# A change to a kernel

A Trainium2 kernel in raw Bass. Each change is traced through the code before it is run; then its result is given, and at the end why.

## The inputs

From the reference program:

~~~python
kernel_name = 'mk_vit_tower_cls_d1_tok_img768_r4_82a4fe'
~~~

The reference program's inputs, by name, type and shape:

~~~text
x: float32 [128, 3, 64, 64]
cls_tok: float32 [1, 1, 192]
L0_tok_W: float32 [192, 768]
L0_tok_b: float32 [192]
L0_tok_pos: float32 [1, 16, 192]
L0_attn_w_qkv: float32 [576, 192]
L0_attn_w_proj: float32 [192, 192]
L0_attn_b_proj: float32 [192]
L0_ffn_f_know: float32 [128, 192, 128]
L0_ffn_r_know: float32 [128, 128, 192]
L0_ffn_W_fk: float32 [192, 64]
L0_ffn_b_fk: float32 [64]
L0_ffn_W_rk: float32 [192, 64]
L0_ffn_b_rk: float32 [64]
L0_ffn_emb_fk: float32 [128, 64]
L0_ffn_emb_rk: float32 [128, 64]
~~~

## The kernel

This version passes the check below. Parts that the changes do not touch are left out, as marked.

~~~python
import concourse.bass as bass
from concourse import mybir
from contextlib import ExitStack
B, NPOS, D = 128, 17, 192
IMGS = 7
P = IMGS * NPOS
NT = -(-B // IMGS)
KC = 6
HC = D // 2
NH, DH = 12, 16
NN, R, DS, K = 128, 128, 64, 4
BS = 64
NBLK = -(-(NT * P * K // BS + NN) // 8) * 8
ITS = NBLK // 4
ROWS = NBLK * BS
MAXB = -(-NT * P // BS)
CI, CM, CO, CU, CE, CB, CT, CP, CN = 0, 128, 247, 375, 503, 505, 505 + NBLK, 505 + NBLK + MAXB, 506 + NBLK + MAXB
NC = CN + 128
def constants(np):
    c = np.zeros((128, NC), np.float32)
    p = np.arange(128)
    c[:, CI:CI + 128] = np.eye(128)
    c[:, CM:CM + P] = (p[:, None] // NPOS) == (np.arange(P)[None] // NPOS)
    c[:, CO:CO + 128] = p[None]
    c[:, CU:CU + 128] = p[:, None] < p[None]
    c[:, CE] = (p // DH) % 2 == 0
    c[:, CE + 1] = (p // DH) % 2 == 1
    c[:, CB:CB + NBLK] = np.arange(NBLK)[None]
    c[:, CT:CT + MAXB] = BS * np.arange(MAXB)[None]
    c[:, CP] = ROWS + p
    c[:, CN:CN + 128] = p[:, None] <= p[None]
    return c
def vit_block(nc, xt_d, wt_d, bias_d, wqkv_d, wproj_d, bproj_d, wmid_d, bmid_d, emb_d, f_d, r_d, const_d, out_d):
    f32, bf16, i32, u32 = mybir.dt.float32, mybir.dt.bfloat16, mybir.dt.int32, mybir.dt.uint32
    ALU, ACT, AX = mybir.AluOpType, mybir.ActivationFunctionType, mybir.AxisListType
    ds = bass.ds
    ctx = ExitStack()
    with ctx:
        def sb(name, shape, dt=f32):
            return ctx.enter_context(nc.sbuf_tensor(name, shape, dt))
        def ps(name):
            return ctx.enter_context(nc.psum_tensor(name, [128, 512], f32))
        def sem(name):
            return ctx.enter_context(nc.semaphore(name))
        xs_d = nc.dram_tensor("xs", [ROWS, D], f32, kind="Internal").ap()
        ys_d = nc.dram_tensor("ys", [ROWS, R], f32, kind="Internal").ap()
        hs_d = nc.dram_tensor("hs", [ROWS, R], f32, kind="Internal").ap()
        zs_d = nc.dram_tensor("zs", [ROWS, D], f32, kind="Internal").ap()
        W = sb("W", [128, NN * 2 * R])
        CST = sb("CST", [128, NC])
        H = sb("H", [P, NT, D])
        X2 = sb("X2", [P, NT, D])
        M = sb("M", [P, NT, 2 * NN], bf16)
        MWORK = sb("MWORK", [128, (NT + 1) * NN])
        MPRE = MWORK[0:P, :].bitcast(bf16).rearrange("p (t n) -> p t n", n=2 * NN)
        XB = MWORK[:, 0:4 * D].rearrange("p (j a d) -> p j a d", j=2, a=2)
        YB = MWORK[0:BS, 4 * D:12 * D].rearrange("p (j b d) -> p j b d", j=2, b=4)
        TOPA = sb("TOPA", [P, NT, 2, K])
        IDXF = sb("IDXF", [P, NT, 2 * K])
        ZS = sb("ZS", [P, NT, 2])
        WTS = sb("WTS", [P, NT, 2, K])
        WSUM = sb("WSUM", [P, NT, 2])
        SLOTS = sb("SLOTS", [P, NT, 2 * K], i32)
        BASE = sb("BASE", [P, 2 * NN])
        RB = sb("RB", [P, 2 * NN])
        SLF = sb("SLF", [P, 2 * K])
        IDST = sb("IDST", [128, 2, K], i32)
        IDS2 = sb("IDS2", [128, 2, K], i32)
        XSTG = sb("XSTG", [128, 2, D])
        G = sb("G", [128, 2, K, D])
        ZERO = G[:].rearrange("p j k d -> p (j k d)")
        XBT = sb("XBT", [128, 2, 512])
        JUNK = XBT[0:P].rearrange("p j (k n) -> p (j k) n", n=NN)
        NB = sb("NB", [128, 2], bf16)
        NBF = sb("NBF", [128, 2])
        NBR = sb("NBR", [128, 2, 128], bf16)
        END = sb("END", [128, 2])
        GE = sb("GE", [128, 2, NBLK], bf16)
        ETF = sb("ETF", [1, 2, NBLK])
        ETAB = sb("ETAB", [1, 2, NBLK], i32)
        UB = sb("UB", [128, 128], bf16)
        UIB = sb("UIB", [128, 128], bf16)
        ONES = sb("ONES", [128, 128], bf16)
        THR = sb("THR", [128, MAXB])
        TICK = sb("TICK", [128, 5])
        used = [NN * R]
        def front(parts, shape, dt=f32):
            n = 1
            for s in shape:
                n *= s
            words = (n + 1) // 2 if dt == bf16 else n
            a = W[0:parts, used[0]:used[0] + words]
            used[0] += words + words % 2
            assert used[0] <= NN * 2 * R
            if dt != f32:
                a = a.bitcast(dt)
            names = "abcde"[:len(shape)]
            if len(shape) > 1:
                a = a.rearrange(f"p ({' '.join(names)}) -> p {' '.join(names)}", **dict(zip(names[1:], shape[1:])))
            return a
        XT = front(128, [2, KC, P])
        WT = front(128, [KC, D])
        WQKV = front(HC, [2, 3 * D])
        WPROJ = front(HC, [2, D])
        WMID = front(HC, [2, 2 * DS])
        BMID = front(128, [2])
        EMB = front(128, [2 * DS])
        ESQ = front(128, [2 * DS])
        ENS = front(128, [6, 2])
        EBD = front(128, [2 * NN])
        BIASE = front(P, [2, D])
        BPROJ = front(P, [D])
        LNC = front(P, [4])
        Y = front(P, [2, D])
        X2P = front(P, [2, D])
        YT = front(HC, [2, 2, P])
        Q = front(HC, [2, 2, 2, P])
        KT = front(HC, [2, 2, P])
        EX = front(HC, [4, P])
        RX = front(HC, [6, P])
        V17 = front(P, [2, NH, DH + 1])
        SM = front(P, [3, 2, 2, P])
        O = front(P, [2, D])
        RD = front(P, [NH])
        OT = front(HC, [2, 2, P])
        X2T = front(HC, [2, 2, P])
        MID = front(128, [2, P])
        L = front(P, [2, 2 * NN])
        EJ = front(P, [2, NN])
        ST = front(P, [2, 6])
        MV = front(P, [4, 2])
        RS = front(P, [4, 6])
        TOPP = front(P, [2, 2, 8])
        IDXP = front(P, [2, 2, 8], u32)
        IDXS = front(P, [2, 2 * K])
        NM = front(P, [2, 2])
        O8 = front(P, [2 * K, NN], bf16)
        A4 = front(P, [2, 2, NN], bf16)
        ID = CST[:, CI:CI + 128]
        IMASK = CST[0:P, CM:CM + P]
        IOTA = CST[0:P, CO:CO + NN]
        PB = [ps(f"PB{i}") for i in range(8)]
        PE_PROJ, PE_MID, PE_E = PB[0][0:P, 0:D], PB[1][:, 0:P], PB[4][0:P, 0:D]
        PE_YT = PB[3][0:HC, 0:2 * P].rearrange("p (c t) -> p c t", c=2)
        PE_X2T = PB[3][0:HC, 2 * P:4 * P].rearrange("p (c t) -> p c t", c=2)
        PE_QK = PB[2][0:HC, 0:4 * P].rearrange("p (c t) -> p c t", c=4)
        PE_S = [PB[3 + r][0:P, 0:4 * P].rearrange("p (c e t) -> p c e t", c=2, e=2) for r in range(3)]
        PE_V = PB[6][0:P, 0:D]
        PE_O = PB[6][0:P, 0:NH * (DH + 1)].rearrange("p (h d) -> p h d", h=NH)
        PE_OT = PB[5][0:HC, 0:2 * P].rearrange("p (c t) -> p c t", c=2)
        PE_L = PB[7][0:P, 0:2 * NN]
        names = """met0 met1 met2 met3 loaded consts_in zeros_set misc_set eb_sq eb_sum eb_sqrt eb_n1 eb_n2 eb_n3 eb_n4 eb_n5 eb_norm eb_T eb_ready
            x_in0 x_in1 emb_done emb_evac st1 stats1 rs1a rs1b rs1c rs1d rs1e rs1f rstd1 y_ready yT_done yT_evac qk_done act_qk qk_ready
            v_done v_ready s_done s_masked o_done o_rec o_normed oT_done oT_evac hb_ready proj_done h2_ready st2 stats2
            rs2a rs2b rs2c rs2d rs2e rs2f rstd2 x2_ready x2_kept x2T_done x2T_evac mid_done mid_evac log_done log_evac max_done idx_done
            topk_done idx_kept negmax z_done o8_done a4_done m_ready mpre_ready
            zeroed f_in f_in_upper r_in cnt_done nb_cmp nb_ready nbr_ready base_done base_ready end_ready ge_ready etab_done etf_ready etab_ready
            w1 w2 w3 w4 w5 w6 weights_ready
            rank_done rb_ready slf_ready slots_ready idst_ready xstg_ready
            scat0 scat1 gidx_ready gath0 gath1 comb1 comb2 comb3 hstg_ready ridx_ready rscat0 rscat1
            g2idx_ready g2a0 g2a1 comb21 comb22 comb23 comb24 out_ready out_stored""".split()
        S = {n: sem(n) for n in names}
        class Stage:
            def __init__(self, n):
                self.rows_in = [sem(f"{n}_rows_in{i}") for i in range(2)]
                self.rows_T, self.rows_T_evac = sem(f"{n}_rows_T"), sem(f"{n}_rows_T_evac")
                self.mm_done, self.mm_evac = sem(f"{n}_mm_done"), sem(f"{n}_mm_evac")
                self.stored = [sem(f"{n}_stored{i}") for i in range(2)]
        FEAT, REST = Stage("feat"), Stage("rest")
        block = ctx.enter_context(nc.Block())
        def need(eng, s, val):
            if not isinstance(val, int) or val > 0:
                eng.wait_ge(S[s] if isinstance(s, str) else s, val)
        def apart(eng):
            eng.wait_ge(S["consts_in"], 16)
        def tile_loop(eng, body, first, last, head, tail):
            assert (last + 1 - tail - first - head) % 2 == 0 and (first + head) % 2 == 0
            for i in range(first, first + head):
                body(i, i % 2)
            with eng.Fori(0, (last + 1 - tail - first - head) // 2) as u:
                body(u * 2 + (first + head), 0)
                body(u * 2 + (first + head + 1), 1)
            for i in range(last + 1 - tail, last + 1):
                body(i, i % 2)
        def front_loop(eng, body):
            tile_loop(eng, body, 0, NT + 2, 4, 4)
        def on(i, s):
            return not isinstance(i, int) or 0 <= i - s < NT
        def pair_sem(i, j):
            return 8 * (i - j) + 16
        @block.sync
        def _(sp):
            sp.dma_start(CST[:], const_d).then_inc(S["consts_in"], 16)
            for dst, src in ((WT, wt_d), (BIASE, bias_d), (WQKV, wqkv_d), (EMB, emb_d),
                             (BMID[:, 0:1], bmid_d), (WPROJ, wproj_d), (BPROJ, bproj_d), (WMID, wmid_d)):
                sp.dma_start(dst, src).then_inc(S["loaded"], 16)
            def load_x(i, j):
                need(sp, "emb_done", i - 1)
                sp.dma_start(XT[:, j], xt_d[ds(i, 1)].rearrange("a p c t -> (a p) c t")).then_inc(S[f"x_in{j}"], 16)
            tile_loop(sp, load_x, 0, NT - 1, 2, 1)
            sp.wait_ge(S["m_ready"], NT)
            sp.wait_ge(S["z_done"], NT)
            sp.wait_ge(S["topk_done"], NT)
            sp.wait_ge(S["negmax"], NT)
            for q in (2, 3):
                sp.dma_start(W[0:HC, q * 8192:(q + 1) * 8192], f_d[:, q * 8192:(q + 1) * 8192]).then_inc(S["f_in_upper"], 16)
            def experts(st, src, dst, n):
                def rows(i):
                    return src[ds(i * 4 * BS, 4 * BS)].rearrange("(a p) d -> p a d", p=128)
                def load(i, j):
                    sp.dma_start(XB[:, j, :, 0:n[0]], rows(i)).then_inc(st.rows_in[j], 16)
                load(0, 0)
                load(1, 1)
                def step(i, j):
                    if not isinstance(i, int) or i + 2 < ITS:
                        need(sp, st.rows_T, i + 1)
                        load(i + 2, j)
                    need(sp, st.mm_evac, i + 1)
                    sp.dma_start(dst[ds(i * 4 * BS, 4 * BS)].rearrange("(b p) d -> p b d", p=BS),
                                 YB[:, j, :, 0:n[1]]).then_inc(st.stored[j], 16)
# ... lines 221 to 230 left out
            def store(i, j):
                need(sp, "out_ready", i + 1)
                sp.dma_start(out_d[ds(i, 1)].rearrange("a t d -> (a t) d"),
                             H[:, ds(i, 1)].rearrange("p a d -> p (a d)")).then_inc(S["out_stored"], 16)
            tile_loop(sp, store, 0, NT - 1, 2, 1)
            sp.wait_ge(S["out_stored"], 16 * NT)
        @block.tensor
        def _(pe):
# ... lines 239 to 241 left out
            pe.wait_ge(S["eb_norm"], 1)
            tr(PB[7][:, 0:128], ESQ, ID).then_inc(S["eb_T"], 1)
            def step(i, j):
                a, b, c, ja, jb, jc = i - 1, i - 2, i - 3, 1 - j, j, 1 - j
                if on(i, 2):
                    need(pe, "v_ready", b + 1)
                    need(pe, "o_normed", b)
                    for r in range(3):
                        need(pe, "s_masked", 3 * b + r + 1)
                        for cc in range(2):
                            for e in range(2):
                                h = 6 * cc + 2 * r + e
                                last = mm(PE_O[:, h], SM[:, r, cc, e], V17[:, jb, h], start=True, stop=True)
                    last.then_inc(S["o_done"], 1)
                if on(i, 3):
                    need(pe, "x2_ready", c + 1)
                    need(pe, "x2T_evac", c)
                    if on(i, 1):
                        need(pe, "yT_evac", a)
                    for cc in range(2):
                        last = tr(PE_X2T[:, cc], X2P[:, jc, cc * HC:(cc + 1) * HC], ID[0:P, 0:P])
                    last.then_inc(S["x2T_done"], 1)
                if on(i, 1):
                    need(pe, "y_ready", a + 1)
                    need(pe, "yT_evac", a)
                    need(pe, "s_masked", 3 * (a - 1) + 1)
                    for cc in range(2):
                        last = tr(PE_YT[:, cc], Y[:, ja, cc * HC:(cc + 1) * HC], ID[0:P, 0:P])
                    last.then_inc(S["yT_done"], 1)
                if on(i, 0):
                    need(pe, S[f"x_in{j}"], pair_sem(i, j))
                    need(pe, "emb_evac", i)
                    need(pe, "s_masked", 3 * (i - 2) + 2)
                    for k in range(KC):
                        last = mm(PE_E, XT[:, j, k], WT[:, k], start=(k == 0), stop=(k == KC - 1))
                    last.then_inc(S["emb_done"], 1)
                if on(i, 2):
                    need(pe, "o_normed", b + 1)
                    need(pe, "oT_evac", b)
                    for cc in range(2):
                        last = tr(PE_OT[:, cc], O[:, jb, cc * HC:(cc + 1) * HC], ID[0:P, 0:P])
                    last.then_inc(S["oT_done"], 1)
                if on(i, 3):
                    need(pe, "x2T_evac", c + 1)
                    need(pe, "mid_evac", c)
                    for cc in range(2):
                        last = mm(PE_MID, WMID[:, cc], X2T[:, jc, cc], start=(cc == 0), stop=(cc == 1))
                    last.then_inc(S["mid_done"], 1)
                if on(i, 1):
                    need(pe, "yT_evac", a + 1)
                    need(pe, "act_qk", a)
                    for m in range(4):
                        for cc in range(2):
                            last = mm(PE_QK[:, m], WQKV[:, cc, m * HC:(m + 1) * HC], YT[:, ja, cc], start=(cc == 0), stop=(cc == 1))
                    last.then_inc(S["qk_done"], 1)
                if on(i, 2):
                    need(pe, "oT_evac", b + 1)
                    need(pe, "h2_ready", b)
                    for cc in range(2):
                        last = mm(PE_PROJ, OT[:, jb, cc], WPROJ[:, cc], start=(cc == 0), stop=(cc == 1))
                    last.then_inc(S["proj_done"], 1)
                if on(i, 1):
                    need(pe, "v_ready", a)
                    for cc in range(2):
                        last = mm(PE_V, YT[:, ja, cc], WQKV[:, cc, 2 * D:3 * D], start=(cc == 0), stop=(cc == 1))
                    last.then_inc(S["v_done"], 1)
                if on(i, 3):
                    need(pe, "mid_evac", c + 1)
                    need(pe, "log_evac", c)
                    if isinstance(c, int) and c == 0:
                        pe.wait_ge(S["eb_ready"], 1)
                    mm(PE_L, MID[:, jc], EBD, start=True, stop=True).then_inc(S["log_done"], 1)
                if on(i, 1):
                    need(pe, "qk_ready", a + 1)
                    if on(i, 0):
                        need(pe, "emb_evac", i + 1)
                    for r in range(3):
                        need(pe, "s_masked", 3 * (a - 1) + r + 1)
                        for cc in range(2):
                            last = mm(PE_S[r][:, cc], KT[32 * r:32 * r + 32, ja, cc], Q[32 * r:32 * r + 32, ja, cc], start=True, stop=True)
                        last.then_inc(S["s_done"], 1)
            front_loop(pe, step)
            pe.wait_ge(S["mpre_ready"], NT)
            pe.wait_ge(S["misc_set"], 1)
            for q in range(2):
# ... lines 327 to 342 left out
            def experts(st, q, na, m, n, wcol):
# ... lines 344 to 349 left out
                            last = tr(PB[j][0:m, t * 128:(t + 1) * 128], XB[:, j, a, cc * m:(cc + 1) * m], ID)
                    last.then_inc(st.rows_T, 1)
                def product(i, j):
                    e = [pe.value_load(ETAB[0:1, q, ds(i * 4 + b, 1)], min_val=0, max_val=(NN - 1) * wcol) for b in range(4)]
                    need(pe, st.rows_T_evac, i + 1)
                    need(pe, st.mm_evac, i - 1)
                    for b in range(4):
                        o = PB[2 + 2 * j + b // 2][0:BS, (b % 2) * n:(b % 2) * n + n]
                        for cc in range(na):
                            col = ((b // 2) * na + cc) * 128 + (b % 2) * BS
                            last = mm(o, XBT[0:m, j, col:col + BS], W[0:m, ds(e[b] + cc * n, n)], start=(cc == 0), stop=(cc == na - 1))
                    last.then_inc(st.mm_done, 1)
                turn(0, 0)
                def step(i, j):
                    if not isinstance(i, int) or i + 1 < ITS:
                        turn(i + 1, 1 - j)
                    product(i, j)
# ... lines 367 to 374 left out
        def _(act):
            A = nc.scalar.activation
# ... lines 377 to 380 left out
            def step(i, j):
                a, b, c, ja, jb, jc = i - 1, i - 2, i - 3, 1 - j, j, 1 - j
                if on(i, 3):
                    need(act, "x2T_done", c + 1)
                    if on(i, 1):
                        need(act, "yT_done", a + 1)
                    need(act, "mid_done", c - 1)
                    nc.scalar.copy(X2T[:, jc], PE_X2T).then_inc(S["x2T_evac"], 1)
                if on(i, 1):
                    need(act, "yT_done", a + 1)
                    need(act, "v_done", a - 1)
                    nc.scalar.copy(YT[:, ja], PE_YT).then_inc(S["yT_evac"], 1)
                if on(i, 2):
                    need(act, "oT_done", b + 1)
                    need(act, "proj_done", b - 1)
                    nc.scalar.copy(OT[:, jb], PE_OT).then_inc(S["oT_evac"], 1)
                if on(i, 3):
                    need(act, "mid_done", c + 1)
                    need(act, "log_done", c - 1)
                    A(MID[:, jc], PE_MID, ACT.Identity, bias=BMID[:, 0:1]).then_inc(S["mid_evac"], 1)
                if on(i, 1):
                    need(act, "qk_done", a + 1)
                    need(act, "qk_ready", a)
                    A(EX, PE_QK, ACT.Exp)
                    A(RX[:, 0:2], PE_QK[:, 0:2], ACT.Relu, scale=CST[0:HC, CE:CE + 1])
                    A(RX[:, 2:4], PE_QK[:, 0:2], ACT.Relu, scale=CST[0:HC, CE + 1:CE + 2])
                    A(RX[:, 4:6], PE_QK[:, 2:4], ACT.Relu).then_inc(S["act_qk"], 1)
                    need(act, "v_done", a + 1)
                    need(act, "o_done", a - 1)
                    if isinstance(a, int) and a == 0:
                        act.wait_ge(S["misc_set"], 1)
                    nc.scalar.copy(V17[:, ja, :, 0:DH], PE_V.rearrange("p (h d) -> p h d", h=NH)).then_inc(S["v_ready"], 1)
                if on(i, 3):
                    need(act, "log_done", c + 1)
                    need(act, "idx_done", c - 1)
                    nc.scalar.copy(L[:, jc], PE_L).then_inc(S["log_evac"], 1)
                    need(act, "negmax", c + 1)
                    need(act, "z_done", c)
                    for q in range(2):
                        last = A(EJ[:, q], L[:, jc, q * NN:(q + 1) * NN], ACT.Exp, bias=NM[:, jc, q:q + 1],
                                 accum_out=ZS[:, ds(c, 1), q:q + 1].rearrange("p a q -> p (a q)"))
                    last.then_inc(S["z_done"], 1)
# ... lines 423 to 433 left out
                def step(i, j):
                    need(act, st.rows_T, i + 1)
                    need(act, st.mm_done, i - 1)
                    nc.scalar.copy(XBT[0:m, j, 0:w], PB[j][0:m, 0:w]).then_inc(st.rows_T_evac, 1)
# ... lines 438 to 441 left out
        def _(dve):
            V = nc.vector
# ... lines 444 to 447 left out
            V.memset(LNC[:, 2:3], 1.5)
            V.memset(XSTG[:], 0.0)
            V.memset(TICK[:], 0.0)
            V.memset(V17[:, :, :, DH:DH + 1], 1.0)
            V.memset(MPRE[:, 0], 0.0)
            dve.wait_ge(S["loaded"], 8 * 16)
            dve.wait_ge(S["consts_in"], 16)
# ... lines 455 to 481 left out
            V.tensor_copy(EBD[0:DS, 0:NN], PB[7][0:DS, 0:NN])
            V.tensor_copy(EBD[DS:128, NN:2 * NN], PB[7][DS:128, 0:NN]).then_inc(S["eb_ready"], 1)
            dve.wait_ge(S["misc_set"], 1)
            def row(buf, t):
                return buf[:, ds(t, 1)].rearrange("p a d -> p (a d)")
            def step(i, j):
                a, b, c, ja, jb, jc = i - 1, i - 2, i - 3, 1 - j, j, 1 - j
                if on(i, 2):
                    need(dve, "o_done", b + 1)
                    V.reciprocal(RD, PE_O[:, :, DH]).then_inc(S["o_rec"], 1)
                    need(dve, "o_rec", b + 1)
                    need(dve, "oT_done", b - 1)
                    V.tensor_tensor(O[:, jb].rearrange("p (h d) -> p h d", h=NH), PE_O[:, :, 0:DH],
                                    RD.rearrange("p (h o) -> p h o", o=1).broadcast_to([P, NH, DH]), ALU.mult).then_inc(S["o_normed"], 1)
                if on(i, 0):
                    need(dve, "emb_done", i + 1)
                    V.tensor_tensor(row(H, i), PE_E, BIASE[:, 0], ALU.add).then_inc(S["emb_evac"], 1)
                    apart(dve)
                    need(dve, "emb_evac", i + 1)
                    apart(dve)
                    V.bn_stats(ST[:, 0], row(H, i)).then_inc(S["st1"], 1)
                    apart(dve)
                    need(dve, "st1", i + 1)
                    apart(dve)
                    V.bn_aggr(MV[:, j], ST[:, 0]).then_inc(S["stats1"], 1)
                if on(i, 1):
                    need(dve, "act_qk", a + 1)
                    for e in range(2):
                        V.scalar_tensor_tensor(Q[:, ja, :, e], EX[:, 0:2], CST[0:HC, CE + e:CE + e + 1], RX[:, 2 * e:2 * e + 2],
                                               ALU.min, ALU.add)
                    V.scalar_tensor_tensor(KT[:, ja], EX[:, 2:4], 1.0, RX[:, 4:6], ALU.min, ALU.add).then_inc(S["qk_ready"], 1)
                if on(i, 0):
                    need(dve, "rstd1", i + 1)
                    need(dve, "yT_done", i - 1)
                    V.tensor_scalar(Y[:, j], row(H, i), MV[:, j, 0:1], RS[:, j, 5:6], ALU.subtract, ALU.mult).then_inc(S["y_ready"], 1)
                if on(i, 2):
                    need(dve, "proj_done", b + 1)
                    need(dve, "hb_ready", b + 1)
                    V.tensor_tensor(row(H, b), PE_PROJ, row(H, b), ALU.add).then_inc(S["h2_ready"], 1)
                    apart(dve)
                    need(dve, "h2_ready", b + 1)
                    apart(dve)
                    V.bn_stats(ST[:, 1], row(H, b)).then_inc(S["st2"], 1)
                    apart(dve)
                    need(dve, "st2", b + 1)
                    apart(dve)
                    V.bn_aggr(MV[:, 2 + jb], ST[:, 1]).then_inc(S["stats2"], 1)
                if on(i, 3):
                    apart(dve)
                    need(dve, "log_evac", c + 1)
                    apart(dve)
                    for q in range(2):
                        last = V.max(TOPP[:, jc, q], L[:, jc, q * NN:(q + 1) * NN])
                    last.then_inc(S["max_done"], 1)
                    need(dve, "max_done", c + 1)
                    V.tensor_scalar(NM[:, jc], TOPP[:, jc, :, 0], -1.0, None, ALU.mult).then_inc(S["negmax"], 1)
                    for q in range(2):
                        last = V.max_index(IDXP[:, jc, q], TOPP[:, jc, q], L[:, jc, q * NN:(q + 1) * NN])
                    last.then_inc(S["idx_done"], 1)
                    V.tensor_copy(TOPA[:, ds(c, 1)].rearrange("p a q k -> p (a q) k"), TOPP[:, jc, :, 0:K])
                    need(dve, "idx_done", c + 1)
                    need(dve, "m_ready", c - 1)
                    need(dve, "idx_kept", c - 1)
                    V.tensor_copy(IDXS[:, jc].rearrange("p (q k) -> p q k", q=2), IDXP[:, jc, :, 0:K]).then_inc(S["topk_done"], 1)
                if on(i, 2):
                    need(dve, "rstd2", b + 1)
                    need(dve, "x2T_done", b - 1)
                    need(dve, "x2_kept", b - 1)
                    V.tensor_scalar(X2P[:, jb], row(H, b), MV[:, 2 + jb, 0:1], RS[:, 2 + jb, 5:6], ALU.subtract, ALU.mult).then_inc(S["x2_ready"], 1)
                if on(i, 1):
                    need(dve, "o_done", a)
                    for r in range(3):
                        need(dve, "s_done", 3 * a + r + 1)
                        V.tensor_tensor(SM[:, r].rearrange("p c e t -> p (c e) t"), PE_S[r].rearrange("p c e t -> p (c e) t"),
                                        IMASK.rearrange("p (o t) -> p o t", o=1).broadcast_to([P, 4, P]), ALU.mult).then_inc(S["s_masked"], 1)
            front_loop(dve, step)
            dve.wait_ge(S["cnt_done"], 1)
            for q in range(2):
# ... lines 560 to 600 left out
            def over_k(t):
                return t[:].rearrange("p t (q o) -> p t q o", o=1).broadcast_to([P, NT, 2, K])
# ... lines 603 to 612 left out
                def step(i, j):
                    need(dve, st.mm_done, i + 1)
                    if not isinstance(i, int) or i >= 2:
                        dve.wait_ge(st.stored[j], 8 * (i - j))
                    for u in range(2):
                        last = V.tensor_copy(YB[:, j, 2 * u:2 * u + 2, 0:n],
                                             PB[2 + 2 * j + u][0:BS, 0:2 * n].rearrange("p (b n) -> p b n", b=2))
                    last.then_inc(st.mm_evac, 1)
# ... lines 621 to 623 left out
            def idx1(i, j):
                if not isinstance(i, int) or i >= 2:
                    dve.wait_ge(S[f"gath{j}"], 32 * (i - j))
                V.tensor_copy(IDST[0:P, j], SLOTS[:, ds(i, 1), 0:K].rearrange("p a k -> p (a k)")).then_inc(S["gidx_ready"], 1)
            def idx_h(i, j):
                if not isinstance(i, int) or i >= 2:
                    dve.wait_ge(S[f"rscat{j}"], 32 * (i - j))
                V.tensor_copy(IDS2[0:P, j], SLOTS[:, ds(i, 1), K:2 * K].rearrange("p a k -> p (a k)")).then_inc(S["ridx_ready"], 1)
            def weight(i, q, k):
                return WTS[:, ds(i, 1), q, k:k + 1].rearrange("p a k -> p (a k)")
# ... lines 634 to 652 left out
            def idx2(i, j):
                if not isinstance(i, int) or i >= 2:
                    dve.wait_ge(S[f"g2a{j}"], 32 * (i - j))
                V.tensor_copy(IDST[0:P, j], SLOTS[:, ds(i, 1), K:2 * K].rearrange("p a k -> p (a k)")).then_inc(S["g2idx_ready"], 1)
# ... lines 657 to 670 left out
        def _(pool):
            GP = nc.gpsimd
# ... lines 673 to 682 left out
                def c(k):
                    return RS[:, r, k:k + 1]
# ... lines 685 to 697 left out
            def step(i, j):
                a, b, c, ja, jb, jc = i - 1, i - 2, i - 3, 1 - j, j, 1 - j
                if on(i, 0):
                    need(pool, "stats1", i + 1)
                    need(pool, "y_ready", i - 1)
                    rstd(j, j, "rs1", i)
                if on(i, 1):
                    need(pool, "y_ready", a + 1)
                    h = H[:, ds(a, 1)].rearrange("p a d -> p (a d)")
                    GP.tensor_tensor(h, h, BPROJ, ALU.add).then_inc(S["hb_ready"], 1)
                if on(i, 2):
                    need(pool, "stats2", b + 1)
                    need(pool, "x2_ready", b - 1)
                    rstd(2 + jb, 2 + jb, "rs2", b)
                    need(pool, "x2_ready", b + 1)
                    GP.tensor_copy(X2[:, ds(b, 1)].rearrange("p a d -> p (a d)"), X2P[:, jb]).then_inc(S["x2_kept"], 1)
                if on(i, 3):
                    need(pool, "topk_done", c + 1)
                    GP.tensor_copy(IDXF[:, ds(c, 1)].rearrange("p a k -> p (a k)"), IDXS[:, jc]).then_inc(S["idx_kept"], 1)
                    for k in range(2 * K):
                        last = GP.tensor_scalar(O8[:, k], IOTA, IDXS[:, jc, k:k + 1], None, ALU.is_equal)
                    last.then_inc(S["o8_done"], 1)
                    need(pool, "o8_done", c + 1)
                    o8 = O8.rearrange("p (q u v) n -> p q u v n", q=2, u=2)
                    for q in range(2):
                        last = GP.tensor_tensor(A4[:, q], o8[:, q, 0], o8[:, q, 1], ALU.add)
                    last.then_inc(S["a4_done"], 1)
                    need(pool, "a4_done", c + 1)
                    m = M[:, ds(c, 1)].rearrange("p a (q n) -> p (a q) n", q=2)
                    GP.tensor_tensor(m, A4[:, :, 0], A4[:, :, 1], ALU.add).then_inc(S["m_ready"], 1)
                    need(pool, "m_ready", c + 1)
                    need(pool, "mpre_ready", c)
                    GP.tensor_tensor(MPRE[:, ds(c + 1, 1)].rearrange("p a n -> p (a n)"), MPRE[:, ds(c, 1)].rearrange("p a n -> p (a n)"),
                                     M[:, ds(c, 1)].rearrange("p a n -> p (a n)"), ALU.add).then_inc(S["mpre_ready"], 1)
            front_loop(pool, step)
            def meet(site, i):
                need(pool, f"met{site}", i)
                GP.tensor_tensor(TICK[:, site:site + 1], TICK[:, 4:5], TICK[:, 4:5], ALU.add).then_inc(S[f"met{site}"], 1)
            def off(ids, j, k):
                return bass.IndirectOffsetOnAxis(ap=ids[:, j, k:k + 1], axis=0)
# ... lines 738 to 776 left out
def kernel(x, cls_tok, L0_tok_W, L0_tok_b, L0_tok_pos, L0_attn_w_qkv, L0_attn_w_proj, L0_attn_b_proj, L0_ffn_f_know,
# ... lines 778 to 787 left out
    def halves(w):
        return w.reshape(2, HC, -1).transpose(1, 0, 2)
    bias = np.zeros((IMGS, NPOS, 2, D), np.float32)
# ... lines 791 to 809 left out
    args = [nc.dram_tensor(k, v.shape, mybir.dt.from_np(v.dtype), kind="ExternalInput").ap() for k, v in arrays.items()]
    out = nc.dram_tensor("out", [NT, P, D], mybir.dt.float32, kind="ExternalOutput").ap()
# ... lines 812 to 815 left out
~~~

## The check

Each version is built for the chip and then run in the instruction-level simulator with its race detector on. The run must end, and the outputs must be finite and agree with the reference within bounds. A version can fail by a data race, a semaphore race, a deadlock, NaN or inf, wrong values, a read of memory that it has not written, or a refusal by the build. The simulator fills memory that was never written with NaN and refuses most reads of bytes that still belong to an earlier tile.

## Change 1, to the kernel above

~~~diff
--- before.py
+++ after.py
@@ -14,8 +14,8 @@
 ITS = NBLK // 4
 ROWS = NBLK * BS
 MAXB = -(-NT * P // BS)
-CI, CM, CO, CU, CE, CB, CT, CP, CN = 0, 128, 247, 375, 503, 505, 505 + NBLK, 505 + NBLK + MAXB, 506 + NBLK + MAXB
-NC = CN + 128
+CI, CM, CO, CU, CE, CB, CT, CP, CN, CG = 0, 128, 247, 375, 503, 505, 505 + NBLK, 505 + NBLK + MAXB, 506 + NBLK + MAXB, 634 + NBLK + MAXB
+NC = CG + 96
 def constants(np):
     c = np.zeros((128, NC), np.float32)
     p = np.arange(128)
@@ -29,6 +29,7 @@
     c[:, CT:CT + MAXB] = BS * np.arange(MAXB)[None]
     c[:, CP] = ROWS + p
     c[:, CN:CN + 128] = p[:, None] <= p[None]
+    c[:, CG:CG + 96] = (p[:, None] // DH) == (np.arange(96)[None] // DH)
     return c
 def vit_block(nc, xt_d, wt_d, bias_d, wqkv_d, wproj_d, bproj_d, wmid_d, bmid_d, emb_d, f_d, r_d, const_d, out_d):
     f32, bf16, i32, u32 = mybir.dt.float32, mybir.dt.bfloat16, mybir.dt.int32, mybir.dt.uint32
@@ -118,10 +119,11 @@
         KT = front(HC, [2, 2, P])
         EX = front(HC, [4, P])
         RX = front(HC, [6, P])
-        V17 = front(P, [2, NH, DH + 1])
+        V32 = front(P, [2, NH, 2 * DH])
+        KS = front(HC, [2, IMGS])
+        QKS = front(HC, [2, P])
         SM = front(P, [3, 2, 2, P])
-        O = front(P, [2, D])
-        RD = front(P, [NH])
+        RD = front(HC, [2, P])
         OT = front(HC, [2, 2, P])
         X2T = front(HC, [2, 2, P])
         MID = front(128, [2, P])
@@ -134,8 +136,7 @@
         IDXP = front(P, [2, 2, 8], u32)
         IDXS = front(P, [2, 2 * K])
         NM = front(P, [2, 2])
-        O8 = front(P, [2 * K, NN], bf16)
-        A4 = front(P, [2, 2, NN], bf16)
+        MP = front(P, [2, NN], bf16)
         ID = CST[:, CI:CI + 128]
         IMASK = CST[0:P, CM:CM + P]
         IOTA = CST[0:P, CO:CO + NN]
@@ -146,14 +147,14 @@
         PE_QK = PB[2][0:HC, 0:4 * P].rearrange("p (c t) -> p c t", c=4)
         PE_S = [PB[3 + r][0:P, 0:4 * P].rearrange("p (c e t) -> p c e t", c=2, e=2) for r in range(3)]
         PE_V = PB[6][0:P, 0:D]
-        PE_O = PB[6][0:P, 0:NH * (DH + 1)].rearrange("p (h d) -> p h d", h=NH)
-        PE_OT = PB[5][0:HC, 0:2 * P].rearrange("p (c t) -> p c t", c=2)
+        PE_O = PB[6][0:HC, 0:2 * P].rearrange("p (c t) -> p c t", c=2)
+        PE_DEN = PB[5][0:HC, 0:2 * P].rearrange("p (c t) -> p c t", c=2)
         PE_L = PB[7][0:P, 0:2 * NN]
         names = """met0 met1 met2 met3 loaded consts_in zeros_set misc_set eb_sq eb_sum eb_sqrt eb_n1 eb_n2 eb_n3 eb_n4 eb_n5 eb_norm eb_T eb_ready
             x_in0 x_in1 emb_done emb_evac st1 stats1 rs1a rs1b rs1c rs1d rs1e rs1f rstd1 y_ready yT_done yT_evac qk_done act_qk qk_ready
-            v_done v_ready s_done s_masked o_done o_rec o_normed oT_done oT_evac hb_ready proj_done h2_ready st2 stats2
+            v_done v_ready s_done s_masked o_done o_rec oT_ready ks_ready qsum qks_ready pick0 pick1 hb_ready proj_done h2_ready st2 stats2
             rs2a rs2b rs2c rs2d rs2e rs2f rstd2 x2_ready x2_kept x2T_done x2T_evac mid_done mid_evac log_done log_evac max_done idx_done
-            topk_done idx_kept negmax z_done o8_done a4_done m_ready mpre_ready
+            topk_done idx_kept negmax z_done m_ready mpre_ready
             zeroed f_in f_in_upper r_in cnt_done nb_cmp nb_ready nbr_ready base_done base_ready end_ready ge_ready etab_done etf_ready etab_ready
             w1 w2 w3 w4 w5 w6 weights_ready
             rank_done rb_ready slf_ready slots_ready idst_ready xstg_ready
@@ -200,7 +201,8 @@
             tile_loop(sp, load_x, 0, NT - 1, 2, 1)
             sp.wait_ge(S["m_ready"], NT)
             sp.wait_ge(S["z_done"], NT)
-            sp.wait_ge(S["topk_done"], NT)
+            sp.wait_ge(S["x2_kept"], NT)
+            sp.wait_ge(S["idx_kept"], NT)
             sp.wait_ge(S["negmax"], NT)
             for q in (2, 3):
                 sp.dma_start(W[0:HC, q * 8192:(q + 1) * 8192], f_d[:, q * 8192:(q + 1) * 8192]).then_inc(S["f_in_upper"], 16)
@@ -243,50 +245,31 @@
             tr(PB[7][:, 0:128], ESQ, ID).then_inc(S["eb_T"], 1)
             def step(i, j):
                 a, b, c, ja, jb, jc = i - 1, i - 2, i - 3, 1 - j, j, 1 - j
+                if on(i, 3):
+                    need(pe, "x2_ready", c + 1)
+                    if on(i, 2):
+                        need(pe, "s_masked", 3 * b + 1)
+                    for cc in range(2):
+                        last = tr(PE_X2T[:, cc], X2P[:, jc, cc * HC:(cc + 1) * HC], ID[0:P, 0:P])
+                    last.then_inc(S["x2T_done"], 1)
+                if on(i, 1):
+                    need(pe, "y_ready", a + 1)
+                    need(pe, "s_masked", 3 * (a - 1) + 1)
+                    for cc in range(2):
+                        last = tr(PE_YT[:, cc], Y[:, ja, cc * HC:(cc + 1) * HC], ID[0:P, 0:P])
+                    last.then_inc(S["yT_done"], 1)
                 if on(i, 2):
                     need(pe, "v_ready", b + 1)
-                    need(pe, "o_normed", b)
                     for r in range(3):
                         need(pe, "s_masked", 3 * b + r + 1)
                         for cc in range(2):
                             for e in range(2):
-                                h = 6 * cc + 2 * r + e
-                                last = mm(PE_O[:, h], SM[:, r, cc, e], V17[:, jb, h], start=True, stop=True)
+                                mm(PE_O[32 * r:32 * r + 32, cc], V32[:, jb, 6 * cc + 2 * r + e], SM[:, r, cc, e],
+                                   start=(e == 0), stop=(e == 1))
+                    need(pe, "qks_ready", b + 1)
+                    for cc in range(2):
+                        last = mm(PE_DEN[:, cc], CST[0:HC, CG:CG + HC], QKS[:, cc], start=True, stop=True)
                     last.then_inc(S["o_done"], 1)
-                if on(i, 3):
-                    need(pe, "x2_ready", c + 1)
-                    need(pe, "x2T_evac", c)
-                    if on(i, 1):
-                        need(pe, "yT_evac", a)
-                    for cc in range(2):
-                        last = tr(PE_X2T[:, cc], X2P[:, jc, cc * HC:(cc + 1) * HC], ID[0:P, 0:P])
-                    last.then_inc(S["x2T_done"], 1)
-                if on(i, 1):
-                    need(pe, "y_ready", a + 1)
-                    need(pe, "yT_evac", a)
-                    need(pe, "s_masked", 3 * (a - 1) + 1)
-                    for cc in range(2):
-                        last = tr(PE_YT[:, cc], Y[:, ja, cc * HC:(cc + 1) * HC], ID[0:P, 0:P])
-                    last.then_inc(S["yT_done"], 1)
-                if on(i, 0):
-                    need(pe, S[f"x_in{j}"], pair_sem(i, j))
-                    need(pe, "emb_evac", i)
-                    need(pe, "s_masked", 3 * (i - 2) + 2)
-                    for k in range(KC):
-                        last = mm(PE_E, XT[:, j, k], WT[:, k], start=(k == 0), stop=(k == KC - 1))
-                    last.then_inc(S["emb_done"], 1)
-                if on(i, 2):
-                    need(pe, "o_normed", b + 1)
-                    need(pe, "oT_evac", b)
-                    for cc in range(2):
-                        last = tr(PE_OT[:, cc], O[:, jb, cc * HC:(cc + 1) * HC], ID[0:P, 0:P])
-                    last.then_inc(S["oT_done"], 1)
-                if on(i, 3):
-                    need(pe, "x2T_evac", c + 1)
-                    need(pe, "mid_evac", c)
-                    for cc in range(2):
-                        last = mm(PE_MID, WMID[:, cc], X2T[:, jc, cc], start=(cc == 0), stop=(cc == 1))
-                    last.then_inc(S["mid_done"], 1)
                 if on(i, 1):
                     need(pe, "yT_evac", a + 1)
                     need(pe, "act_qk", a)
@@ -294,17 +277,30 @@
                         for cc in range(2):
                             last = mm(PE_QK[:, m], WQKV[:, cc, m * HC:(m + 1) * HC], YT[:, ja, cc], start=(cc == 0), stop=(cc == 1))
                     last.then_inc(S["qk_done"], 1)
+                if on(i, 0):
+                    need(pe, S[f"x_in{j}"], pair_sem(i, j))
+                    need(pe, "s_masked", 3 * (i - 2) + 2)
+                    for k in range(KC):
+                        last = mm(PE_E, XT[:, j, k], WT[:, k], start=(k == 0), stop=(k == KC - 1))
+                    last.then_inc(S["emb_done"], 1)
+                if on(i, 3):
+                    need(pe, "x2T_evac", c + 1)
+                    need(pe, "mid_evac", c)
+                    for cc in range(2):
+                        last = mm(PE_MID, WMID[:, cc], X2T[:, jc, cc], start=(cc == 0), stop=(cc == 1))
+                    last.then_inc(S["mid_done"], 1)
+                if on(i, 1):
+                    need(pe, "v_ready", a)
+                    need(pe, "oT_ready", a)
+                    for cc in range(2):
+                        last = mm(PE_V, YT[:, ja, cc], WQKV[:, cc, 2 * D:3 * D], start=(cc == 0), stop=(cc == 1))
+                    last.then_inc(S["v_done"], 1)
                 if on(i, 2):
-                    need(pe, "oT_evac", b + 1)
+                    need(pe, "oT_ready", b + 1)
                     need(pe, "h2_ready", b)
                     for cc in range(2):
                         last = mm(PE_PROJ, OT[:, jb, cc], WPROJ[:, cc], start=(cc == 0), stop=(cc == 1))
                     last.then_inc(S["proj_done"], 1)
-                if on(i, 1):
-                    need(pe, "v_ready", a)
-                    for cc in range(2):
-                        last = mm(PE_V, YT[:, ja, cc], WQKV[:, cc, 2 * D:3 * D], start=(cc == 0), stop=(cc == 1))
-                    last.then_inc(S["v_done"], 1)
                 if on(i, 3):
                     need(pe, "mid_evac", c + 1)
                     need(pe, "log_evac", c)
@@ -316,7 +312,8 @@
                     if on(i, 0):
                         need(pe, "emb_evac", i + 1)
                     for r in range(3):
-                        need(pe, "s_masked", 3 * (a - 1) + r + 1)
+                        if r == 2:
+                            need(pe, "oT_ready", a)
                         for cc in range(2):
                             last = mm(PE_S[r][:, cc], KT[32 * r:32 * r + 32, ja, cc], Q[32 * r:32 * r + 32, ja, cc], start=True, stop=True)
                         last.then_inc(S["s_done"], 1)
@@ -350,7 +347,9 @@
                             last = tr(PB[j][0:m, t * 128:(t + 1) * 128], XB[:, j, a, cc * m:(cc + 1) * m], ID)
                     last.then_inc(st.rows_T, 1)
                 def product(i, j):
-                    e = [pe.value_load(ETAB[0:1, q, ds(i * 4 + b, 1)], min_val=0, max_val=(NN - 1) * wcol) for b in range(4)]
+                    _, e = nc.values_load_multi_w_load_instructions(ETAB[0:1, q, ds(i * 4, 4)], engines=[mybir.EngineType.PE],
+                                                                    min_val=0, max_val=(NN - 1) * wcol,
+                                                                    skip_runtime_bounds_check_because="ETAB is clamped to the last neuron")
                     need(pe, st.rows_T_evac, i + 1)
                     need(pe, st.mm_evac, i - 1)
                     for b in range(4):
@@ -390,14 +389,6 @@
                     need(act, "yT_done", a + 1)
                     need(act, "v_done", a - 1)
                     nc.scalar.copy(YT[:, ja], PE_YT).then_inc(S["yT_evac"], 1)
-                if on(i, 2):
-                    need(act, "oT_done", b + 1)
-                    need(act, "proj_done", b - 1)
-                    nc.scalar.copy(OT[:, jb], PE_OT).then_inc(S["oT_evac"], 1)
-                if on(i, 3):
-                    need(act, "mid_done", c + 1)
-                    need(act, "log_done", c - 1)
-                    A(MID[:, jc], PE_MID, ACT.Identity, bias=BMID[:, 0:1]).then_inc(S["mid_evac"], 1)
                 if on(i, 1):
                     need(act, "qk_done", a + 1)
                     need(act, "qk_ready", a)
@@ -405,11 +396,19 @@
                     A(RX[:, 0:2], PE_QK[:, 0:2], ACT.Relu, scale=CST[0:HC, CE:CE + 1])
                     A(RX[:, 2:4], PE_QK[:, 0:2], ACT.Relu, scale=CST[0:HC, CE + 1:CE + 2])
                     A(RX[:, 4:6], PE_QK[:, 2:4], ACT.Relu).then_inc(S["act_qk"], 1)
+                if on(i, 3):
+                    need(act, "mid_done", c + 1)
+                    need(act, "log_done", c - 1)
+                    A(MID[:, jc], PE_MID, ACT.Identity, bias=BMID[:, 0:1]).then_inc(S["mid_evac"], 1)
+                if on(i, 1):
                     need(act, "v_done", a + 1)
                     need(act, "o_done", a - 1)
                     if isinstance(a, int) and a == 0:
                         act.wait_ge(S["misc_set"], 1)
-                    nc.scalar.copy(V17[:, ja, :, 0:DH], PE_V.rearrange("p (h d) -> p h d", h=NH)).then_inc(S["v_ready"], 1)
+                    v32 = V32[:, ja].rearrange("p (h e) d -> p h e d", e=2)
+                    v = PE_V.rearrange("p (h e d) -> p h e d", e=2, d=DH)
+                    nc.scalar.copy(v32[:, :, 0, 0:DH], v[:, :, 0])
+                    nc.scalar.copy(v32[:, :, 1, DH:2 * DH], v[:, :, 1]).then_inc(S["v_ready"], 1)
                 if on(i, 3):
                     need(act, "log_done", c + 1)
                     need(act, "idx_done", c - 1)
@@ -448,7 +447,7 @@
             V.memset(LNC[:, 2:3], 1.5)
             V.memset(XSTG[:], 0.0)
             V.memset(TICK[:], 0.0)
-            V.memset(V17[:, :, :, DH:DH + 1], 1.0)
+            V.memset(V32, 0.0)
             V.memset(MPRE[:, 0], 0.0)
             dve.wait_ge(S["loaded"], 8 * 16)
             dve.wait_ge(S["consts_in"], 16)
@@ -488,22 +487,10 @@
                 a, b, c, ja, jb, jc = i - 1, i - 2, i - 3, 1 - j, j, 1 - j
                 if on(i, 2):
                     need(dve, "o_done", b + 1)
-                    V.reciprocal(RD, PE_O[:, :, DH]).then_inc(S["o_rec"], 1)
+                    V.reciprocal(RD, PE_DEN).then_inc(S["o_rec"], 1)
                     need(dve, "o_rec", b + 1)
-                    need(dve, "oT_done", b - 1)
-                    V.tensor_tensor(O[:, jb].rearrange("p (h d) -> p h d", h=NH), PE_O[:, :, 0:DH],
-                                    RD.rearrange("p (h o) -> p h o", o=1).broadcast_to([P, NH, DH]), ALU.mult).then_inc(S["o_normed"], 1)
-                if on(i, 0):
-                    need(dve, "emb_done", i + 1)
-                    V.tensor_tensor(row(H, i), PE_E, BIASE[:, 0], ALU.add).then_inc(S["emb_evac"], 1)
-                    apart(dve)
-                    need(dve, "emb_evac", i + 1)
-                    apart(dve)
-                    V.bn_stats(ST[:, 0], row(H, i)).then_inc(S["st1"], 1)
-                    apart(dve)
-                    need(dve, "st1", i + 1)
-                    apart(dve)
-                    V.bn_aggr(MV[:, j], ST[:, 0]).then_inc(S["stats1"], 1)
+                    need(dve, "proj_done", b - 1)
+                    V.tensor_tensor(OT[:, jb], PE_O, RD, ALU.mult).then_inc(S["oT_ready"], 1)
                 if on(i, 1):
                     need(dve, "act_qk", a + 1)
                     for e in range(2):
@@ -511,13 +498,37 @@
                                                ALU.min, ALU.add)
                     V.scalar_tensor_tensor(KT[:, ja], EX[:, 2:4], 1.0, RX[:, 4:6], ALU.min, ALU.add).then_inc(S["qk_ready"], 1)
                 if on(i, 0):
-                    need(dve, "rstd1", i + 1)
-                    need(dve, "yT_done", i - 1)
-                    V.tensor_scalar(Y[:, j], row(H, i), MV[:, j, 0:1], RS[:, j, 5:6], ALU.subtract, ALU.mult).then_inc(S["y_ready"], 1)
+                    need(dve, "emb_done", i + 1)
+                    V.tensor_tensor(row(H, i), PE_E, BIASE[:, 0], ALU.add).then_inc(S["emb_evac"], 1)
+                    apart(dve)
+                    need(dve, "emb_evac", i + 1)
+                    apart(dve)
+                    V.bn_stats(ST[:, 0], row(H, i)).then_inc(S["st1"], 1)
+                if on(i, 1):
+                    need(dve, "qk_ready", a + 1)
+                    need(dve, "qks_ready", a)
+                    V.tensor_reduce(KS, KT[:, ja].rearrange("p c (m t) -> p c m t", m=IMGS), axis=AX.X, op=ALU.add).then_inc(S["ks_ready"], 1)
+                if on(i, 0):
+                    apart(dve)
+                    need(dve, "st1", i + 1)
+                    apart(dve)
+                    V.bn_aggr(MV[:, j], ST[:, 0]).then_inc(S["stats1"], 1)
+                if on(i, 1):
+                    need(dve, "o_done", a)
+                    V.tensor_tensor(QKS, Q[:, ja, :, 0], Q[:, ja, :, 1], ALU.add).then_inc(S["qsum"], 1)
+                    need(dve, "ks_ready", a + 1)
+                    need(dve, "qsum", a + 1)
+                    q4 = QKS.rearrange("p c (m t) -> p (c m) t", m=IMGS)
+                    V.tensor_tensor(q4, q4, KS.rearrange("p c (m o) -> p (c m) o", o=1).broadcast_to([HC, 2 * IMGS, NPOS]),
+                                    ALU.mult).then_inc(S["qks_ready"], 1)
                 if on(i, 2):
                     need(dve, "proj_done", b + 1)
                     need(dve, "hb_ready", b + 1)
                     V.tensor_tensor(row(H, b), PE_PROJ, row(H, b), ALU.add).then_inc(S["h2_ready"], 1)
+                if on(i, 0):
+                    need(dve, "rstd1", i + 1)
+                    V.tensor_scalar(Y[:, j], row(H, i), MV[:, j, 0:1], RS[:, j, 5:6], ALU.subtract, ALU.mult).then_inc(S["y_ready"], 1)
+                if on(i, 2):
                     apart(dve)
                     need(dve, "h2_ready", b + 1)
                     apart(dve)
@@ -533,6 +544,13 @@
                     for q in range(2):
                         last = V.max(TOPP[:, jc, q], L[:, jc, q * NN:(q + 1) * NN])
                     last.then_inc(S["max_done"], 1)
+                if on(i, 1):
+                    need(dve, "o_done", a)
+                    for r in range(3):
+                        need(dve, "s_done", 3 * a + r + 1)
+                        V.tensor_tensor(SM[:, r].rearrange("p c e t -> p (c e) t"), PE_S[r].rearrange("p c e t -> p (c e) t"),
+                                        IMASK.rearrange("p (o t) -> p o t", o=1).broadcast_to([P, 4, P]), ALU.mult).then_inc(S["s_masked"], 1)
+                if on(i, 3):
                     need(dve, "max_done", c + 1)
                     V.tensor_scalar(NM[:, jc], TOPP[:, jc, :, 0], -1.0, None, ALU.mult).then_inc(S["negmax"], 1)
                     for q in range(2):
@@ -540,20 +558,27 @@
                     last.then_inc(S["idx_done"], 1)
                     V.tensor_copy(TOPA[:, ds(c, 1)].rearrange("p a q k -> p (a q) k"), TOPP[:, jc, :, 0:K])
                     need(dve, "idx_done", c + 1)
-                    need(dve, "m_ready", c - 1)
                     need(dve, "idx_kept", c - 1)
                     V.tensor_copy(IDXS[:, jc].rearrange("p (q k) -> p q k", q=2), IDXP[:, jc, :, 0:K]).then_inc(S["topk_done"], 1)
                 if on(i, 2):
                     need(dve, "rstd2", b + 1)
-                    need(dve, "x2T_done", b - 1)
                     need(dve, "x2_kept", b - 1)
                     V.tensor_scalar(X2P[:, jb], row(H, b), MV[:, 2 + jb, 0:1], RS[:, 2 + jb, 5:6], ALU.subtract, ALU.mult).then_inc(S["x2_ready"], 1)
-                if on(i, 1):
-                    need(dve, "o_done", a)
-                    for r in range(3):
-                        need(dve, "s_done", 3 * a + r + 1)
-                        V.tensor_tensor(SM[:, r].rearrange("p c e t -> p (c e) t"), PE_S[r].rearrange("p c e t -> p (c e) t"),
-                                        IMASK.rearrange("p (o t) -> p o t", o=1).broadcast_to([P, 4, P]), ALU.mult).then_inc(S["s_masked"], 1)
+                if on(i, 3):
+                    need(dve, "topk_done", c + 1)
+                    need(dve, "m_ready", c)
+                    for k in range(K):
+                        for q in range(2):
+                            m, at = MP[:, q], IDXS[:, jc, q * K + k:q * K + k + 1]
+                            if k == 0:
+                                V.tensor_scalar(m, IOTA, at, None, ALU.is_equal).then_inc(S[f"pick{q}"], 1)
+                            else:
+                                need(dve, f"pick{q}", c * (K - 1) + k)
+                                last = V.scalar_tensor_tensor(row(M, c)[:, q * NN:(q + 1) * NN] if k == K - 1 else m,
+                                                              IOTA, at, m, ALU.is_equal, ALU.add)
+                                if k < K - 1:
+                                    last.then_inc(S[f"pick{q}"], 1)
+                    last.then_inc(S["m_ready"], 1)
             front_loop(dve, step)
             dve.wait_ge(S["cnt_done"], 1)
             for q in range(2):
@@ -714,17 +739,6 @@
                 if on(i, 3):
                     need(pool, "topk_done", c + 1)
                     GP.tensor_copy(IDXF[:, ds(c, 1)].rearrange("p a k -> p (a k)"), IDXS[:, jc]).then_inc(S["idx_kept"], 1)
-                    for k in range(2 * K):
-                        last = GP.tensor_scalar(O8[:, k], IOTA, IDXS[:, jc, k:k + 1], None, ALU.is_equal)
-                    last.then_inc(S["o8_done"], 1)
-                    need(pool, "o8_done", c + 1)
-                    o8 = O8.rearrange("p (q u v) n -> p q u v n", q=2, u=2)
-                    for q in range(2):
-                        last = GP.tensor_tensor(A4[:, q], o8[:, q, 0], o8[:, q, 1], ALU.add)
-                    last.then_inc(S["a4_done"], 1)
-                    need(pool, "a4_done", c + 1)
-                    m = M[:, ds(c, 1)].rearrange("p a (q n) -> p (a q) n", q=2)
-                    GP.tensor_tensor(m, A4[:, :, 0], A4[:, :, 1], ALU.add).then_inc(S["m_ready"], 1)
                     need(pool, "m_ready", c + 1)
                     need(pool, "mpre_ready", c)
                     GP.tensor_tensor(MPRE[:, ds(c + 1, 1)].rearrange("p a n -> p (a n)"), MPRE[:, ds(c, 1)].rearrange("p a n -> p (a n)"),
~~~

### Trace

1. Hunks, in order.
   - Constants: CG and 96 columns are added, so NC grows by 96.
   - Front buffers: V17 becomes V32, KS, QKS and MP are added, RD is reshaped, and O, O8 and A4 are dropped.
   - PSUM: PE_O becomes channel-major in PB[6], and PE_DEN in PB[5] replaces PE_OT.
   - Semaphores: five removed, six added.
   - Sync: the waits before the upper load change.
   - Tensor: the step is reordered, several waits are dropped, and `value_load` becomes a multi-load.
   - Scalar: the OT copy is dropped, MID moves, and V is copied in two parts.
   - Vector: new denominator path, split normalisation, and M built here.
   - Pool: the M construction is removed.

2. Sizes. NT=19, NBLK=272, MAXB=36, NC=634+272+36+96=1038. CN+128 equals CG, so nothing overlaps. The front buffers in words: 9340 through RX, V32 768 gives 10108, KS 14, QKS 238, SM 1428 gives 11788, RD 238, OT 476, X2T 476, MID 238 gives 13216, L 512, EJ 256, the small ones through NM give 14112, MP 128 gives 14240. The room is 16384. SBUF words: W 32768, CST 1038, H and X2 7296, M 2432, MWORK 2560, G 1536, XBT 1024, ETF and ETAB 1088, the rest about 2240, in all 51984 words = 207936 bytes. The Trainium skill gives about 208 KiB = 212992 usable. Padding of 32 bytes for some 32 tensors still fits.

3. Does the new attention product have the right layout? `PE_S[r][:, cc]` is key by (e, query). `mm(PE_O[32 * r:32 * r + 32, cc], V32[..., 6*cc+2*r+e], SM[:, r, cc, e], start=(e == 0)...)` contracts 119 keys into 32 channels. Even heads sit in columns 0:16 and odd heads in 16:32, with zeros elsewhere, so e=0 plus e=1 fills 32r..32r+31. That is channel 96cc+32r+16e+d, the order WPROJ expects. The start for cc=1 clears bits in the same bank and quadrant, but cc=0 has already finished both matmuls. Output partitions start at 0, 32 and 64, which are legal column tiles, and all use full rows, so the row-tile collision rule is not met.

4. Who writes the zeros of V32? `V.memset(V32, 0.0)` does, and ACT waits misc_set at a==0 before its first copy. The memset now overlaps ACT's writes, so it must be ordered before them. The `misc_set` increment is in left-out lines; the printed lines show nothing against its following the memset. Reuse of a V32 half waits `o_done, a - 1`, the read of tile a-2.

5. Denominator. Q[e=0]+Q[e=1] restores q, because the CE masks are complementary, also inside the min. KS sums KT over 17 tokens per image. `q4` has shape [96,14,17] and KS broadcasts to it. CG sums the 16 channels of each head and spreads the result over them. This equals the masked column sum of S. Hazards: KS is read after ks_ready a+1, QKS after qsum a+1; KS reuse waits `qks_ready, a`; QKS reuse waits `o_done, a`, which is DEN of a-1. The Q writes carry no increment, but KT's later one on the same FIFO engine does. All close.

6. PB[5]. DEN(b) follows `s_masked, 3*b+r+1` with r=2, so the S[2](b) read is over. S[2](a) at the same step waits `oT_ready, a`, equal to b+1, so the reciprocal is over. At i=1 that wait is zero and no DEN exists. At i=20, b=18, step 19 waited oT_ready 18. Closed.

7. PB[6]. O(b) waits v_ready b+1. V(a) waits v_ready a and oT_ready a. DVE reads O between o_done and oT_ready. `V.tensor_tensor(OT[:, jb], PE_O, RD, ALU.mult)` has one PSUM input, which is legal. OT reuse waits `proj_done, b - 1`. Closed.

8. PB[3]. `x2T` waits s_masked 3b+1; YT(a-1) was evacuated before QK of the previous step. X2T(c-1) was evacuated before MID of the previous step, so the dropped `x2T_evac, c` is implied. ACT's X2T copy waits `yT_done, a + 1` when Y transposes exist, so no transpose runs under it. S[0] comes after QK (yT_evac a+1) and MID (x2T_evac c+1). At i=21, b is off, but step 20 waited s_masked 57. Closed.

9. PB[4]. `need(pe, "emb_evac", i)` is gone. For i>=2, S at step i-1 waited emb_evac i. At i=1 step 0 has no S; there `y_ready, a + 1`=1 comes after emb_evac 1 on DVE. E waits s_masked 3(i-2)+2. S[1](a-1) was masked before O. Closed.

10. Dropped SBUF waits. Y[j] overwrites tile i-2, transposed in PE step i-1; DVE has passed `emb_done, i + 1`, which is later on PE. The Trainium skill states that matmuls complete in program order. X2P[jb] overwrites tile b-2, transposed in PE step i-1; DVE passed `o_done, b + 1` of step i. Q and KT of a-2 were read before s_done waits already met.

11. M on DVE. Each tile adds 3 to pick0 and pick1. At c=0 the waits are 1, 2, 3; at c=7, 22, 23, 24; at c=18, 55, 56, 57. Each equals the count after the preceding write. MP reuse waits `m_ready, c`; IDXS is read after topk_done c+1. IDXS reuse waits idx_kept c-1 for Pool, and DVE's own older reads are covered by an earlier m_ready. Eight picks of distinct indices give the same 0/1 sums in bf16. Pool reads M after m_ready c+1.

12. Upper W load. Is a front reader still alive? m_ready 19 ends DVE, z_done 19 ends ACT and follows log_done, while x2_kept and idx_kept end Pool's X2P, BPROJ, RS and IDXS reads. BPROJ's read precedes x2_kept on Pool. Pool's MPRE add is outside the front region. Closed.

13. Cycle search, step i. PE: x2T (x2_ready from DVE step i-1), yT, O (v_ready and qks_ready from i-1), QK (ACT's YT copy, needs v_done a-1), E, MID, V (oT_ready, DVE's first act), PROJ, L (mid_evac; ACT reaches it after EX), S (qk_ready, emb_evac). DVE: OT, Q/KT, H, KS, QKS, h2 (proj_done, before S on PE), Y (Pool rstd1), st2, max (log_evac, after V copy), SM (s_done), NM, X2P (rstd2), M. Pool at step i needs m_ready of step i-1 first, already issued. ACT's negmax wait comes after L evacuation, and DVE's SM needs only S, which needs nothing from that ACT wait. At i=0 only E, H, stats, Pool's rstd1 and Y run. At i=3 all parts are on. At i=21 only part 3 remains. No cycle.

14. The multi-load reads `ETAB[0:1, q, ds(i * 4, 4)]`, the same four entries; e[0..3] are used as before. Experts and turn are partly left out, and the builder call's body is not visible; nothing printed makes it illegal. Semaphores grow by one.

15. No fault was found. The riskiest new access is S[2] over the denominator in PB[5], closed by `need(pe, "oT_ready", a)` at r==2. Remaining doubt lies in the multi-load call and the unseen misc_set increment. The forecast is a pass.

Verdict before the run: it passes the check (chance of passing: 84 in 100).

### Result

The version passed the check.

## Why change 1 passed

A near version failed with a data race:

~~~text
PsumBankConflict: PSUM bank conflict (core 0): PE WRITE(PB6) and the earlier DVE READ(PB6) both use PSUM bank 6, partitions 0-31, and nothing orders them: the earlier instruction is DVE instruction #59 and engine PE is only synchronized with DVE instructions through #57.
Prior Instruction I-1967 : DVE TensorTensor wait:S[o_rec]>=1 out=[dt.float32@W_set+28410:[[32768, 96], [1, 238]]] in=[dt.float32@PB6_set:[[512, 96], [1, 238]], dt.float32@W_set+28172:[[32768, 96], [1, 238]]] op=AluOpType.mult  update:S[oT_ready]++1
[cut]
~~~

From that version to this one:

~~~diff
--- before.py
+++ after.py
@@ -202,5 +202,6 @@
             sp.wait_ge(S["m_ready"], NT)
             sp.wait_ge(S["z_done"], NT)
-            sp.wait_ge(S["topk_done"], NT)
+            sp.wait_ge(S["x2_kept"], NT)
+            sp.wait_ge(S["idx_kept"], NT)
             sp.wait_ge(S["negmax"], NT)
             for q in (2, 3):
@@ -247,5 +248,6 @@
                 if on(i, 3):
                     need(pe, "x2_ready", c + 1)
-                    need(pe, "s_masked", 3 * (c + 1) + 1)
+                    if on(i, 2):
+                        need(pe, "s_masked", 3 * b + 1)
                     for cc in range(2):
                         last = tr(PE_X2T[:, cc], X2P[:, jc, cc * HC:(cc + 1) * HC], ID[0:P, 0:P])
@@ -290,4 +292,5 @@
                 if on(i, 1):
                     need(pe, "v_ready", a)
+                    need(pe, "oT_ready", a)
                     for cc in range(2):
                         last = mm(PE_V, YT[:, ja, cc], WQKV[:, cc, 2 * D:3 * D], start=(cc == 0), stop=(cc == 1))
~~~

The easiest place to break is PSUM bank 6, which `PE_V` and `PE_O` share. In one step PE writes O for tile b, DVE reads it in `V.tensor_tensor(OT[:, jb], PE_O, RD, ALU.mult)`, and PE then writes V for tile a = b + 1. `need(pe, "oT_ready", a)` before the V matmuls means oT_ready >= b + 1, so that read has finished.

The near version lacked this line there. Its `need(pe, "v_ready", a)` covers only ACT's copy of the older V. The message names the DVE read, with `wait:S[o_rec]>=1` and `update:S[oT_ready]++1`, which is tile b = 0. The PE instruction is cut from the message; it is likely the V matmul of tile a = 1 at i = 2. The later `need(pe, "oT_ready", a)` at `r == 2` comes after V on PE, and the one before `PE_PROJ` does too, so neither protects it.

The deciding rule is in the message: two engines used one bank on partitions 0-31 and "nothing orders them". The Trainium skill's PSUM page agrees: accesses by two engines to one bank and quadrant must be kept apart. On a chip this overlap can raise a collision or return wrong data; not run.

The trace in hindsight. The forecast was right. Step 7 decided it: V(a) waits `oT_ready` a, equal to b + 1, while DVE reads O. Step 15 ranked the denominator bank as riskiest, but step 7 had already closed the bank that the near version broke. Recounted: 14240 front words, 51984 SBUF words or 207936 bytes, and pick waits 22, 23, 24 at c = 7. Step 4 rested on left-out lines for the `misc_set` increment, and step 14 on an unseen builder call; the pass settles both for the simulator.

To carry over. When a PSUM bank is shared by two products and the waits on its readers are dropped or moved, check that a wait covering the last reader stands ahead of the next matmul into that bank in queue order, and not only a later wait on the same semaphore.
